# A change to a kernel

A Trainium2 kernel in raw Bass. Each change is traced through the code before it is run; then its result is given, and at the end why.

## The inputs

From the reference program:

~~~python
kernel_name = 'mk_flamingo_gated_d4_seqx_r8_2fc57e'
~~~

The reference program's inputs, by name, type and shape:

~~~text
x: float32 [4, 512, 128]
ctx_1024: float32 [4, 154, 128]
fside_Bx16xSxS2_0: float32 [4, 16, 512, 154]
mask_1x1xSxS2_ik0: int32 [1, 1, 512, 154]
g_xattn: float32 [4]
g_ffn: float32 [4]
L0_xattn_Wq: float32 [128, 128]
L0_xattn_Wk: float32 [128, 128]
L0_xattn_Wv: float32 [128, 128]
L0_xattn_Wo: float32 [128, 128]
L0_xattn_W1: float32 [512, 128]
L0_xattn_b1: float32 [512]
L0_xattn_W2: float32 [128, 512]
L0_xattn_b2: float32 [128]
L0_xattn_g1: float32 [128]
L0_xattn_be1: float32 [128]
L0_xattn_g2: float32 [128]
L0_xattn_be2: float32 [128]
L0_ffn_Wr: float32 [128, 8]
L0_ffn_W1: float32 [8, 128, 512]
L0_ffn_W3: float32 [8, 128, 512]
L0_ffn_W2: float32 [8, 512, 128]
L1_xattn_W_Q: float32 [128, 1024]
L1_xattn_W_K: float32 [128, 1024]
L1_xattn_W_V: float32 [128, 1024]
L1_xattn_W_O: float32 [1024, 128]
L1_ffn_router_w: float32 [16, 128]
L1_ffn_router_bias: float32 [16]
L1_ffn_up_proj: float32 [16, 128, 64]
L1_ffn_gate_proj: float32 [16, 128, 64]
L1_ffn_down_proj: float32 [16, 64, 128]
L1_ffn_sh_gate: float32 [128, 128]
L1_ffn_sh_up: float32 [128, 128]
L1_ffn_sh_down: float32 [128, 128]
L2_xattn_Wq: float32 [128, 128]
L2_xattn_bq: float32 [128]
L2_xattn_Wk: float32 [128, 128]
L2_xattn_bk: float32 [128]
L2_xattn_Wv: float32 [128, 128]
L2_xattn_bv: float32 [128]
L2_xattn_Wo: float32 [128, 128]
L2_xattn_bo: float32 [128]
L2_ffn_Wr: float32 [8, 128]
L2_ffn_W1: float32 [8, 128, 512]
L2_ffn_W2: float32 [8, 512, 128]
L3_xattn_Wk: float32 [128, 128]
L3_xattn_Wv: float32 [128, 128]
L3_xattn_bv: float32 [128]
L3_xattn_Wq: float32 [128, 128]
L3_xattn_bq: float32 [128]
L3_xattn_Wo: float32 [128, 128]
L3_xattn_bo: float32 [128]
L3_ffn_ln1_w: float32 [128]
L3_ffn_ln1_b: float32 [128]
L3_ffn_q_w: float32 [128, 128]
L3_ffn_q_b: float32 [128]
L3_ffn_k_w: float32 [128, 128]
L3_ffn_k_b: float32 [128]
L3_ffn_v_w: float32 [128, 128]
L3_ffn_v_b: float32 [128]
L3_ffn_o_w: float32 [128, 128]
L3_ffn_o_b: float32 [128]
L3_ffn_ln2_w: float32 [128]
L3_ffn_ln2_b: float32 [128]
L3_ffn_router_w: float32 [128, 16]
L3_ffn_fc1_w: float32 [16, 128, 512]
L3_ffn_fc1_b: float32 [16, 512]
L3_ffn_fc2_w: float32 [16, 512, 128]
L3_ffn_fc2_b: float32 [16, 128]
~~~

## The kernel

This version passes the check below. Parts that the changes do not touch are left out, as marked.

~~~python
from contextlib import ExitStack, contextmanager
import numpy as np
import concourse.bass as bass
from concourse import mybir
ALU = mybir.AluOpType
ACT = mybir.ActivationFunctionType
F32 = mybir.dt.float32
I32 = mybir.dt.int32
AX_X = mybir.AxisListType.X
P = 128
B, S, D = 4, 512, 128
NT = B * S // P
TB = S // P
S2 = 154
KM_, KR = 128, S2 - 128
H = 16
# ... lines 17 to 21 left out
LOW = -3.0e38
MASKED = -1.0e30
NOWHERE = 1.0e6
UL2 = 6
PAY = D + 2
# ... lines 27 to 58 left out
    at, cols = 0, []
# ... lines 60 to 67 left out
COLS = ["L0_xattn_g1", "L0_xattn_be1", "L2_xattn_bq", "L2_xattn_bk", "L3_xattn_bq", "L3_ffn_q_b", "L3_ffn_k_b",
# ... lines 69 to 79 left out
    def __init__(self, eng, sem, base=0):
        self.eng, self.sem, self.base, self.i, self.per, self.k = eng, sem, base, 0, 0, 0
    def done(self, ins):
        ins.then_inc(self.sem, 1)
        self.k += 1
    def wait(self):
        self.eng.wait_ge(self.sem, self.i * self.per + (self.base + self.k))
# ... lines 87 to 94 left out
        self.cleared, self.sent, self.back, self.got = 0, 0, [0, 0], 0
@contextmanager
def stage(nc, m, name):
    m.now_sems = []
    def sem(s):
        m.now_sems.append(nc.alloc_semaphore(f"{name}_{s}"))
        return m.now_sems[-1]
    yield sem
    for s in m.last_sems:
        nc.release_semaphore(s)
    m.last_sems = m.now_sems
def clear_last(m, sp):
    for s in m.last_sems:
        sp.sem_clear(s)
def ln_stats_vector(nc, dve, own, stats, tmp, src, var_ready, std_ready, std_count=1):
# ... lines 110 to 139 left out
def attention(nc, m, c):
    nm, dv, tiles, mode = c["name"], c["dv"], c["tiles"], c["mode"]
    W = dv + 1
    n = len(tiles)
    NTL = B * n
    KB = H * dv // P
    OB = 1 if dv == 8 else HG
    OH = H // OB
# ... lines 148 to 150 left out
    NZ = TB if mode == "bias" else 2
    NKM = B if mode == "causal" else 2
    VC = min(512, H * dv)
    COL = dv == 8
    with ExitStack() as ctx:
        sb = lambda s, shape: ctx.enter_context(nc.sbuf_tensor(f"{nm}_{s}", shape, F32))
        ps = lambda s, shape: ctx.enter_context(nc.psum_tensor(f"{nm}_{s}", shape, F32))
        sem = ctx.enter_context(stage(nc, m, nm))
        stats, ln = sb("stats", [P, NT, 6]), sb("ln", [P, 9, NT])
        xn, xnT = sb("xn", [P, 2, D]), sb("xnT", [P, 2, P])
        G = sb("G", [P, B, H, S2])
        Z = sb("Z", [P, NZ, H, S2])
        if mode == "bias":
            room = m.pair[:].rearrange("p a t d -> p (a t d)")[:, 0:H * S2].rearrange("p (h k) -> p h k", k=S2)
            keys_of = [sb("KM", [P, H, S2])[:], room]
        else:
            KM = Z if mode == "mask" else sb("KM", [P, NKM, H, S2])
            keys_of = [KM[:, j] for j in range(NKM)]
        Zr = sb("Zr", [P, 2, HG, RR])
        mask = sb("mask", [P, TB, S2]) if mode == "mask" else None
        mx = sb("mx", [P, 2, H])
        E, Er = sb("E", [P, 2, H, P]), sb("Er", [RR, 2, HG, P])
        KT = E[:].rearrange("p a h q -> p (a h q)")[:, 0:2 * KB * S2].rearrange("p (a j k) -> p a j k", a=2, k=S2)
        V, Vr = sb("V", [P, B, H, W]), sb("Vr", [RR, B, HG, HG * W])
        On, rin, OT = sb("On", [P, H, dv]), sb("rin", [P, H, 1]), sb("OT", [P, KB, P])
# ... lines 176 to 181 left out
        psS, psT, psO = ps("psS", [P, 2, 512]), ps("psT", [P, 2, 512]), ps("psO", [P, 2, 512])
        psM, psY = ps("psM", [P, 512]), ps("psY", [P, 512])
        own_v = sem("own_v")
        var_ready, std_ready = sem("var_ready"), sem("std_ready")
        loaded, bias_in = sem("loaded"), [sem(f"bias_in{i}") for i in range(TB if mode == "bias" else 0)]
        ctr_ready, kv_full, kv_free = sem("ctr_ready"), sem("kv_full"), sem("kv_free")
        r_full, r_free, g_full, g_free, km_ready = sem("r_full"), sem("r_free"), sem("g_full"), sem("g_free"), sem("km_ready")
        xn_ready, x_full, x_done = sem("xn_ready"), sem("x_full"), sem("x_done")
# ... lines 190 to 195 left out
        s_full, s_free, t_full, t_free = sem("s_full"), sem("s_free"), sem("t_full"), sem("t_free")
        o_full, o_free, m_full, m_free = sem("o_full"), sem("o_free"), sem("m_full"), sem("m_free")
        y_full, y_free, z_ready = sem("y_full"), sem("y_free"), sem("z_ready")
        yr_full, yr_free = (sem("yr_full"), sem("yr_free")) if mode == "causal" else (None, None)
        block = ctx.enter_context(nc.Block())
        kv_bank = [psS[:, 0], psS[:, 1], psO[:, 0], psO[:, 1]]
        r_bank = [psM[:], psY[:]]
# ... lines 203 to 213 left out
        def _(sp):
            clear_last(m, sp)
            if mode == "mask":
                sp.dma_start(maski[:], m.mask.rearrange("(i p) k -> p i k", p=P)).then_inc(loaded, 16)
            if mode == "bias":
                for i in range(TB):
                    sp.dma_start(Z[:, i], m.bias[0, :, i * P:(i + 1) * P].rearrange("h p k -> p h k")).then_inc(bias_in[i], 16)
                with sp.Fori(0, B - 1) as b:
                    for i in range(TB):
                        sp.wait_ge(t_full, At(b, i, TB).n(NTT, NTT * (NZ + 1)))
                        sp.dma_start(Z[:, i], m.bias[bass.ds(b + 1, 1), :, i * P:(i + 1) * P].rearrange(
                            "o h p k -> p (o h) k")).then_inc(bias_in[i], 16)
# ... lines 226 to 332 left out
        def _(pe):
# ... lines 334 to 398 left out
            def scores(t, g):
                w = min(GH, H - GH * g)
                hs = slice(GH * g, GH * g + w)
                if g == 0:
                    pe.wait_ge(x_done, t.n(1, 1))
                pe.wait_ge(s_free, t.n(NG, g + 1))
                last = pe.matmul(psS[:, g % 2, 0:w * S2], xnT[:, t.par],
                                 G[:, t.among(1), hs].rearrange("p o h k -> p (o h k)"), start=True, stop=mode != "causal")
                if mode == "causal":
                    last = pe.matmul(psS[:, g % 2, 0:w * S2], bqr[:],
                                     KM[:, t.among(1), hs].rearrange("p o h k -> p (o h k)"), start=False, stop=True)
                last.then_inc(s_full, 1)
            def turn_x(t):
                pe.wait_ge(xn_ready, t.n(1, 1))
                pe.wait_ge(m_free, t.n(NV, NV))
                pe.wait_ge(x_done, t.n(1, 0)) if not t.static() or t.r >= 1 else None
                pe.transpose(psM[:, 0:P], xn[:, t.par], m.ident).then_inc(x_full, 1)
# ... lines 416 to 425 left out
            def project(t):
# ... lines 427 to 449 left out
            def values(t, g):
# ... lines 451 to 505 left out
        def _(dve):
# ... lines 507 to 549 left out
            def normalise(t):
                at = t.b * TB + tiles[t.k]
                at = slice(at, at + 1) if t.static() else bass.ds(at, 1)
                src, mean, r = m.X[:, at].rearrange("p o d -> p (o d)"), ln[:, 0, at], ln[:, 1, at]
                if mode == "bias":
                    nc.vector.tensor_scalar(m.XN[:, at].rearrange("p o d -> p (o d)"), src, mean, r, ALU.subtract, ALU.mult)
                dve.wait_ge(x_full, t.n(1, 1))
                nc.vector.tensor_scalar(xn[:, t.par], src, mean, r, ALU.subtract, ALU.mult).then_inc(xn_ready, 1)
            def maxima(t, g):
                w = min(GH, H - GH * g)
                if g == 0:
                    if mode == "bias":
                        dve.wait_ge(bias_in[t.k], t.b * 16 + 16)
                    dve.wait_ge(t_full, t.n(NTT, NTT))
                    dve.wait_ge(z_ready, t.n(2 * HG, 2 * HG))
                dve.wait_ge(s_full, t.n(NG, 2 * NG + g + 1))
                nc.vector.memset(pad[:, t.k * NG + g:t.k * NG + g + 1], 0.0)
                for hh in range(w):
                    h = GH * g + hh
                    add = Z[:, t.k, h] if mode == "bias" else mask[:, t.k] if mode == "mask" else m.causal[tiles[t.k]]
# ... lines 570 to 573 left out
            def residual(t):
                at = t.b * TB + tiles[t.k]
                at = slice(at, at + 1) if t.static() else bass.ds(at, 1)
                x = m.X[:, at, :].rearrange("p o d -> p (o d)")
                dve.wait_ge(y_full, t.n(1, 2))
                if mode == "causal" and t.k == 0:
                    own.done(nc.vector.tensor_copy(ys[:], psY[:, 0:D]))
                    own.wait()
                if mode == "bias":
                    x1 = m.X1[:, at, :].rearrange("p o d -> p (o d)")
                    dve.wait_ge(xn_ready, t.n(1, 1))
                    nc.vector.tensor_tensor(x1, psY[:, 0:D], m.XN[:, at].rearrange("p o d -> p (o d)"), ALU.add
                                            ).then_inc(y_free, 1)
                else:
                    nc.vector.scalar_tensor_tensor(x, psY[:, 0:D], m.gate(c["gate"]), x, ALU.mult, ALU.add
                                                   ).then_inc(y_free, 1)
                if mode == "causal" and t.k == n - 1:
                    dve.wait_ge(yr_full, t.b + 1)
                    for i in range(2):
                        at = t.b * TB + i
                        at = slice(at, at + 1) if t.static() else bass.ds(at, 1)
                        x = m.X[:, at, :].rearrange("p o d -> p (o d)")
                        last = nc.vector.scalar_tensor_tensor(x, psY[:, 0:D], m.gate(c["gate"]), x, ALU.mult, ALU.add)
                    last.then_inc(yr_free, 1)
            def divide(t, o):
# ... lines 599 to 604 left out
                else:
                    dve.wait_ge(o_full, t.n(OB, 2 * OB + o + 1))
                    out = psO[:, bank, 0:OH * W].rearrange("p (h d) -> p h d", d=W)
                hs = slice(o * OH, (o + 1) * OH)
                own.done(nc.vector.reciprocal(rin[:, hs], out[:, :, dv:W]))
                own.wait()
                nc.vector.tensor_tensor(On[:, hs], out[:, :, 0:dv], rin[:, hs].broadcast_to([P, OH, dv]), ALU.mult
                                        ).then_inc(o_free, 1)
            def step(t):
                u, o = t + -2, t + -1
                for g in range(NG):
                    if (t + 1).exists(NTL):
                        maxima(t + 1, g)
                    if COL and g == 1 and u.exists(NTL):
                        divide(u, 0)
                    if not COL and 1 <= g <= OB and o.exists(NTL):
                        divide(o, g - 1)
                    if g == 2 and (t + 2).exists(NTL):
                        normalise(t + 2)
                    if not COL and g == 3 and u.exists(NTL):
                        residual(u)
                if COL and u.exists(NTL):
                    residual(u)
            def around(i):
                if i is not None:
                    own.loop(i, n * OB + (mode == "causal"))
# ... lines 631 to 636 stand in the diff
        ps = lambda s, shape: ctx.enter_context(nc.psum_tensor(f"{name}_{s}", shape, F32))
        sem = ctx.enter_context(stage(nc, m, name))
        stats, ln = sb("stats", [P, NT, 6]), sb("ln", [P, 9, NT])
        psT = ps("psT", [P, NT // TB, 512])
        own_v, var_ready, std_ready = sem("own_v"), sem("var_ready"), sem("std_ready")
        x_ready, t_full, xt_ready = sem("x_ready"), sem("t_full"), sem("xt_ready")
        if router:
            r = Router(nc, sb, ps, sem, m, router)
        block = ctx.enter_context(nc.Block())
        @block.sync
        def _(sp):
            clear_last(m, sp)
            if name == "L0n1":
                sp.wait_ge(m.rest_loaded, 16 * (len(KEPT) - NFIRST))
        @block.scalar
        def _(act):
            act.wait_ge(var_ready, 1)
            nc.scalar.activation(ln[:, 8], ln[:, 7], ACT.Sqrt).then_inc(std_ready, 1)
            for c in range(NT // TB if turn else 0):
                act.wait_ge(t_full, c + 1)
                dst_t = m.XT[:, c * 512:(c + 1) * 512]
                if w is None:
                    nc.scalar.copy(dst_t, psT[:, c]).then_inc(xt_ready, 1)
                else:
                    nc.scalar.activation(dst_t, psT[:, c], ACT.Identity, bias=b, scale=w).then_inc(xt_ready, 1)
            if router:
                r.scalar(act)
        @block.tensor
        def _(pe):
            for t in range(NT if turn else 0):
                pe.wait_ge(x_ready, t + 1)
                last = pe.transpose(psT[:, t // TB, (t % TB) * P:(t % TB + 1) * P], dst[:, t], m.ident)
                if t % TB == TB - 1:
                    last.then_inc(t_full, 1)
            if router:
                r.tensor(pe, xt_ready)
        @block.vector
        def _(dve):
            own = Own(dve, own_v)
            ln_stats_vector(nc, dve, own, stats, ln, src, var_ready, std_ready)
            for t in range(NT):
                nc.vector.tensor_scalar(dst[:, t], src[:, t], ln[:, 0, t:t + 1], ln[:, 1, t:t + 1], ALU.subtract, ALU.mult
                                        ).then_inc(x_ready, 1)
            if router:
                r.vector(dve, own)
class Router:
    def __init__(self, nc, sb, ps, sem, m, c):
        self.nc, self.m, self.c = nc, m, c
        E = c["E"]
# ... lines 686 to 695 left out
    def tensor(self, pe, xt_ready):
        c, m = self.c, self.m
        for t in range(NT):
            pe.wait_ge(xt_ready, t // TB + 1)
            last = pe.matmul(self.psL[:, t], m.XT[:, t * P:(t + 1) * P], c["w"], start=(t == 0), stop=(t == NT - 1),
                             skip_group_check=True)
# ... lines 702 to 713 left out
        last = nc.scalar.activation(v[:, 3], v[:, 2], ACT.Exp)
# ... lines 715 to 790 left out
            step(nc.vector.tensor_scalar(m.slot_share[:], v[:, 6:8], m.gate(c["gate"]), None, ALU.mult))
# ... lines 792 to 811 left out
        step(nc.vector.tensor_tensor(self.be[:, 2], self.be[:, 1], m.const["rows"].broadcast_to([P, NBLOCKS]), ALU.add))
        step(nc.vector.tensor_copy(m.block_rows[:], self.be[:, 2]))
    def positions(self, dve, own, step):
# ... lines 815 to 818 left out
        for k in range(ks):
            sums = self.psC[:, k, 256:256 + n].rearrange("p (t e) -> p t e", e=E)
# ... lines 821 to 834 left out
def experts(nc, m, name, c):
    EB, split, J = c["w1"].shape[0], c.get("split", 1), c["w1"].shape[2] // P
    C = NT // TB
    U = min(4, EB)
    glu = "w3" in c
    acc = c["dst"]
    with ExitStack() as ctx:
        sb = lambda s, shape: ctx.enter_context(nc.sbuf_tensor(f"{name}_{s}", shape, F32))
        ps = lambda s, shape: ctx.enter_context(nc.psum_tensor(f"{name}_{s}", shape, F32))
        sem = ctx.enter_context(stage(nc, m, name))
# ... lines 845 to 850 left out
        psY = ps("psY", [P, 2 * split, 512])
        w_in = [sem(f"w_in{u}") for u in range(U)]
        a_full, a_free, b_full, b_free = sem("a_full"), sem("a_free"), sem("b_full"), sem("b_free")
        y_full, y_free, part = sem("y_full"), sem("y_free"), sem("part")
        block = ctx.enter_context(nc.Block())
# ... lines 856 to 865 left out
        def _(sp):
            clear_last(m, sp)
            for u in range(U):
                load(sp, lambda a: a[u], u)
            if EB > U:
                with sp.Fori(0, EB // U - 1) as i:
                    for u in range(U):
                        sp.wait_ge(y_full, i * (U * C) + ((u + 1) * C + 2))
                        load(sp, lambda a: a[bass.ds(i * U + (U + u), 1)].rearrange(
                            "o p f -> p (o f)" if len(a.shape) == 3 else "o p j f -> p (o j) f"), u)
# ... lines 876 to 942 left out
                def gate(k):
                    for j in range(J):
                        x = n.take()
                        bank = j % 2 if J > 1 else k % 2
                        dve.wait_ge(a_free, x + 3)
                        dve.wait_ge(b_full, x + 1)
                        nc.vector.tensor_tensor(h[:, k % 2, j], h[:, k % 2, j], psB[:, bank], ALU.mult).then_inc(b_free, 1)
# ... lines 950 to 983 left out
    slots, results = m.slots[c["key"]], m.results[c["key"]]
    cleared, sent0, back0 = m.cleared, m.sent, list(m.back)
# ... lines 986 to 988 left out
    m.back = [back0[p] + TOT // 2 * per[p] for p in range(2)]
    with ExitStack() as ctx:
        sb = lambda s, shape: ctx.enter_context(nc.sbuf_tensor(f"{name}_{s}", shape, F32))
        ps = lambda s, shape: ctx.enter_context(nc.psum_tensor(f"{name}_{s}", shape, F32))
        sem = ctx.enter_context(stage(nc, m, name))
# ... lines 994 to 1001 left out
        psT, psA, psY = ps("psT", [P, 2, 512]), ps("psA", [P, 2, 512]), ps("psY", [P, 2, 512])
# ... lines 1003 to 1008 left out
        t_full, t_free = sem("t_full"), sem("t_free")
# ... lines 1010 to 1012 left out
        y_full, y_free, y_ready, summed = sem("y_full"), sem("y_free"), sem("y_ready"), sem("summed")
        block = ctx.enter_context(nc.Block())
# ... lines 1015 to 1138 left out
                def gate(k):
                    w = units[k][2] * P
                    for j in range(J):
                        x = n.take()
                        dve.wait_ge(a_free, x + 3)
                        dve.wait_ge(b_full, x + (2 * J + 1))
                        nc.vector.tensor_tensor(h[:, k % 2, j, 0:w], h[:, k % 2, j, 0:w], psB[:, j % 2, 0:w], ALU.mult
                                                ).then_inc(b_free, 1)
# ... lines 1147 to 1211 left out
def add_layer(nc, m, name, src, gate, w=None, b=None):
    with ExitStack() as ctx:
        own_v = ctx.enter_context(stage(nc, m, name))("own")
        block = ctx.enter_context(nc.Block())
        @block.sync
        def _(sp):
            clear_last(m, sp)
        @block.vector
        def _(dve):
            own = Own(dve, own_v)
            if w is not None:
                own.done(nc.vector.tensor_tensor(src[:], src[:], w.unsqueeze(1).broadcast_to([P, NT, D]), ALU.mult))
                own.wait()
                own.done(nc.vector.tensor_tensor(src[:], src[:], b.unsqueeze(1).broadcast_to([P, NT, D]), ALU.add))
                own.wait()
            nc.vector.scalar_tensor_tensor(m.X[:], src[:], m.gate(gate), m.X[:], ALU.mult, ALU.add)
def single_head(nc, m):
    nm, w = "L3x", m.w
    SC = 1.0 / float(np.sqrt(np.float32(D)))
    BK = B * S2
    with ExitStack() as ctx:
        sb = lambda s, shape: ctx.enter_context(nc.sbuf_tensor(f"{nm}_{s}", shape, F32))
        ps = lambda s, shape: ctx.enter_context(nc.psum_tensor(f"{nm}_{s}", shape, F32))
        sem = ctx.enter_context(stage(nc, m, nm))
        stats, ln = sb("stats", [P, NT, 6]), sb("ln", [P, 9, NT])
        xnT = sb("xnT", [P, 2, 512])
        KT, G, V, Vr = sb("KT", [P, BK]), sb("G", [P, BK]), sb("V", [P, B, D]), sb("Vr", [KR, B, D])
        bqr, nmx, nms = sb("bqr", [P, P]), sb("nmx", [P, 2, TB]), sb("nms", [P, 2, TB])
        rs, rin = sb("rs", [P, 2, TB]), sb("rin", [P, 2, TB])
        pr = sb("pr", [P, 2, TB, S2])
        PT, PTr, OT = sb("PT", [P, 512]), sb("PTr", [KR, 512]), sb("OT", [P, 512])
        psX, psS, psP, psPr = ps("psX", [P, 512]), ps("psS", [P, 2, 512]), ps("psP", [P, 512]), ps("psPr", [P, 512])
        psO, psY, psK = ps("psO", [P, 512]), ps("psY", [P, 512]), ps("psK", [P, 512])
        own_v, var_ready, std_ready = sem("own_v"), sem("var_ready"), sem("std_ready")
        b_ready, k_full, k_done, g_full, g_done, v_full, v_done = (
            sem(s) for s in ("b_ready", "k_full", "k_done", "g_full", "g_done", "v_full", "v_done"))
        xn_ready, x_full, xt_done = sem("xn_ready"), sem("x_full"), sem("xt_done")
        s_full, m_ready, e_ready, p_ready = sem("s_full"), sem("m_ready"), sem("e_ready"), sem("p_ready")
# ... lines 1250 to 1255 left out
        def _(sp):
            clear_last(m, sp)
# ... lines 1258 to 1377 left out
def self_attention(nc, m, d):
# ... lines 1379 to 1385 left out
    max_parts = nc.dram_tensor("max_parts", (B * HG, 3, HG, S), BF).ap()
    with ExitStack() as ctx0:
        VW = H * (DH + 1) + 24
# ... lines 1389 to 1459 left out
            def _(sp):
                clear_last(m, sp)
                sp.wait_ge(lo_ready, C)
                for i in range(3):
                    sp.dma_start(q_parts[i].rearrange("j p t -> p j t"), parts[:, 0, i:i + 1].broadcast_to([P, 3, NT * P])
                                 ).then_inc(stored, 16)
                sp.wait_ge(lo_ready, 2 * C)
                sp.dma_start(k_parts.rearrange("s p t -> p s t"), parts[:, 1]).then_inc(stored, 16)
                sp.wait_ge(stored, 64)
        with ExitStack() as ctx:
# ... lines 1470 to 1480 left out
            E = sb("E", [P, 2, HG, EW])
# ... lines 1482 to 1557 left out
            def _(pool):
                with pool.Fori(0, B) as i:
                    for r in range(4):
                        g = At(i, r)
                        pool.wait_ge(av_full, g.n(1, 1))
                        nc.gpsimd.tensor_copy(VG[:, g.par], V[:, bass.ds(i * TB, TB), r * HG * (DH + 1):r * HG * (DH + 1) + VW4]
                                              ).then_inc(vg_ready, 1)
            @block.tensor
            def _(pe):
# ... lines 1567 to 1573 left out
                def scores(g, h):
                    if h == 0:
                        pe.wait_ge(stack_in[g.slot], g.b * ND + ND)
                    for k, group in enumerate(SG):
                        pe.wait_ge(s_free, g.n(12, 3 * h + k + 1))
                        tiles = place(group, lambda t: (t + 1) * P)
                        for n, (t, at, wd) in enumerate(tiles):
                            pe.matmul(psS[:, k, at:at + wd], QS[0:TR, g.slot, h, t * P:(t + 1) * P], KS[0:TR, g.slot, h, 0:wd],
                                      start=(n == 0), stop=False, skip_group_check=True)
                            last = pe.matmul(psS[:, k, at + wd - P:at + wd], identb[:], trilb[:], start=False,
                                             stop=(n == len(tiles) - 1), skip_group_check=True)
                        last.then_inc(s_full, 1)
                def shifted(g, h):
                    if h == 0:
                        pe.wait_ge(max_in[g.par], g.i * 32 + 16 * (g.r // 2 + 1))
                    for k, group in enumerate(TG):
                        pe.wait_ge(t_free, g.n(12, 3 * h + k + 1))
                        tiles = place(group, lambda t: (TB - t) * P)
# ... lines 1592 to 1597 left out
                def values(g, j):
                    if j == 0:
                        pe.wait_ge(t_free, g.n(12, 15))
                        pe.wait_ge(vg_ready, g.n(1, 1))
                        pe.wait_ge(og_done, g.n(1, 1))
                    for h in range(HG):
                        last = pe.matmul(psO[32 * h:32 * h + 32, j * P:S], VG[:, g.par, j, h * (DH + 1):h * (DH + 1) + 32],
                                         E[:, g.par, h, EO[j]:EO[j] + S - j * P], start=(j == 0), stop=(j == TB - 1),
                                         skip_group_check=True)
                    if j == TB - 1:
                        last.then_inc(av_full, 1)
# ... lines 1609 to 1654 left out
            def _(act):
# ... lines 1656 to 1679 left out
                for b in range(B):
# ... lines 1681 to 1683 left out
                    nc.scalar.copy(OT[:, b % 2], psT[:, b % 2]).then_inc(ot_done, 1)
            @block.vector
            def _(dve):
# ... lines 1687 to 1690 left out
                own.wait()
                nc.vector.tensor_copy(triub[:], m.const["triu"]).then_inc(const_ready, 1)
                def maxima(g, h):
                    for k, group in enumerate(SG):
                        dve.wait_ge(s_full, g.n(12, 3 * h + k + 1))
# ... lines 1696 to 1698 left out
                def cut_maxima(g):
# ... lines 1700 to 1703 left out
                    own.wait()
                    own.done(nc.vector.tensor_copy(mparts[:, :, 0], mr[:, 0]))
                    own.wait()
                    own.done(nc.vector.tensor_tensor(mr[:, 1], mr[:, 0], mparts[:, :, 0], ALU.subtract))
                    own.wait()
                    own.done(nc.vector.tensor_copy(mparts[:, :, 1], mr[:, 1]))
                    own.wait()
                    nc.vector.tensor_tensor(mparts[:, :, 2], mr[:, 1], mparts[:, :, 1], ALU.subtract).then_inc(mp_ready, 1)
                    dve.wait_ge(mp_ready, g.n(1, 1))
                def divide(g):
# ... lines 1714 to 1716 left out
                    nc.vector.reciprocal(rin[:], out[:, :, :, DH:DH + 1]).then_inc(rin_done, 1)
                    dve.wait_ge(rin_done, g.n(1, 1))
                    rows = bass.ds(g.b * TB, TB) if not isinstance(g.b, int) else slice(g.b * TB, (g.b + 1) * TB)
# ... lines 1720 to 1733 left out
                    else:
                        own.end((NGR - 4) // 4)
                over_steps(dve, step, around)
                for b in range(B):
                    dve.wait_ge(y_full, b + 1)
                    x = m.XN[:, b * TB:(b + 1) * TB].rearrange("p t d -> p (t d)")
                    nc.vector.tensor_tensor(x, x, psS[:, b % 2], ALU.add).then_inc(y_done, 1)
def stage_list(nc, m, d, upto):
    w = m.w
    def share(E, split):
        return lambda i, U, u, q, t: m.comb[:, t, bass.ds(i * (U * split) + (u * split + q), 1)]
    attention(nc, m, dict(name="L0", dv=8, tiles=range(TB), mode="bias", gate=0, clear=["L0"],
                          wq=w["L0_xattn_Wq"][:], wk=w["L0_xattn_Wk"][:], wv=w["L0_xattn_Wv"][:],
                          wo=w["L0_xattn_Wo"][:].unsqueeze(1)))
    norm_transpose(nc, m, "L0n1", m.X1, m.XN, m.col("L0_xattn_g1"), m.col("L0_xattn_be1"))
    experts(nc, m, "L0h", dict(w1=d["L0_xattn_W1"].unsqueeze(0), w2=d["L0_xattn_W2"].unsqueeze(0), act=ACT.Gelu,
                               b1=d["L0_xattn_b1"].unsqueeze(0), b2=lambda i, U, u: m.row("L0_xattn_b2"),
                               dst=m.X1, share=lambda *a: m.ones[:, 0:1]))
    norm_transpose(nc, m, "L0n2", m.X1, m.XN, turn=False)
    add_layer(nc, m, "L0a", m.XN, 0, m.wide("L0_xattn_g2"), m.wide("L0_xattn_be2"))
    if upto == 0: return
    norm_transpose(nc, m, "L0r", m.X, m.XN, router=dict(E=8, kind="L0", w=w["L0_ffn_Wr"][:], gate=4, comb=m.comb[:, :, 0:8]))
# ... lines 1756 to 1764 stand in the diff
                               dst=m.X, share=lambda *a: m.gate(5)))
    experts(nc, m, "L1f", dict(w1=d["L1_ffn_gate_proj"], w3=d["L1_ffn_up_proj"], w2=d["L1_ffn_down_proj"], act=ACT.Silu,
                               dst=m.X, share=share(16, 2), split=2))
    if upto == 3: return
    attention(nc, m, dict(name="L2", dv=8, tiles=[2, 3], mode="causal", gate=2, clear=[],
                          wq=w["L2_xattn_Wq"][:], wk=w["L2_xattn_Wk"][:], wv=w["L2_xattn_Wv"][:],
                          wo=w["L2_xattn_Wo"][:].unsqueeze(1)))
    if upto == 4: return
    norm_transpose(nc, m, "L2r", m.X, m.XN, router=dict(E=8, kind="L2", w=w["L2_ffn_Wr"][:], gate=6, comb=m.comb[:, :, 0:8]))
    routed_experts(nc, m, "L2f", dict(w1=d["L2_ffn_W1"], w2=d["L2_ffn_W2"], act=ACT.Silu, rows=m.XN,
                                      U=UL2, chunks=[BT], blocks=NBLOCKS, key="L2"))
    if upto == 5: return
    single_head(nc, m)
    if upto == 6: return
    norm_transpose(nc, m, "L3n0", m.X, m.XN, turn=False)
    norm_transpose(nc, m, "L3n1", m.XN, m.X1, m.col("L3_ffn_ln1_w"), m.col("L3_ffn_ln1_b"))
    self_attention(nc, m, d)
    norm_transpose(nc, m, "L3r", m.XN, m.X1, m.col("L3_ffn_ln2_w"), m.col("L3_ffn_ln2_b"),
                   router=dict(E=16, kind="L3", w=w["L3_ffn_router_w"][:], gate=7, comb=m.comb[:]))
    add_layer(nc, m, "L3a", m.XN, 7)
    routed_experts(nc, m, "L3f", dict(w1=d["L3_ffn_fc1_w"], w2=d["L3_ffn_fc2_w"], b1=d["L3_ffn_fc1_b"], b2=d["L3_ffn_fc2_b"],
                                      act=ACT.Gelu, rows=m.X1, scale=m.col("L3_ffn_ln2_w"), bias=m.col("L3_ffn_ln2_b"),
                                      U=8, chunks=[2], key="L3"))
# ... lines 1788 to 1826 left out
def setup(nc, ctx, m, d):
# ... lines 1828 to 1840 left out
    rows, cols = sb("rows", [P, len(ROWS), D]), sb("cols", [P, len(COLS)])
# ... lines 1842 to 1850 left out
    m.block_rows = ctx.enter_context(nc.sbuf_tensor("block_rows", [P, NBLOCKS], I32))
    m.slots = {k: nc.dram_tensor("slots" + k, (n, PAY), F32).ap()
               for k, n in (("L0", 8 * CAP0), ("L2", NBLOCKS * BLOCK), ("L3", 16 * CAP3))}
    m.results = {k: nc.dram_tensor("results" + k, (2 * NT * P, D), F32).ap() for k in m.slots}
# ... lines 1855 to 1858 left out
    m.zeroed = ctx.enter_context(nc.semaphore("zeroed"))
    m.empty_ready = ctx.enter_context(nc.semaphore("empty_ready"))
    m.w = {}
    for k in KEPT:
        shape = list(d[k].shape)
# ... lines 1864 to 1866 left out
    loaded, gates_in = ctx.enter_context(nc.semaphore("loaded")), ctx.enter_context(nc.semaphore("gates_in"))
# ... lines 1868 to 1888 left out
        def _(dve):
            nc.vector.memset(m.empty[:, :, 0:D], 0.0).then_inc(m.empty_ready, 1)
            nc.vector.memset(m.empty[:, :, D:D + 1], NOWHERE).then_inc(m.empty_ready, 1)
            nc.vector.memset(m.empty[:, :, D + 1:PAY], 0.0).then_inc(m.empty_ready, 1)
        @block.scalar
        def _(act):
            act.dma_start(gates[:, 0:4], d["g_xattn"].broadcast_to([P, 4])).then_inc(gates_in, 16)
            act.dma_start(gates[:, 4:8], d["g_ffn"].broadcast_to([P, 4])).then_inc(gates_in, 16)
            act.wait_ge(gates_in, 32)
            nc.scalar.activation(gates[:], gates[:], ACT.Tanh).then_inc(tanh_done, 1)
            act.wait_ge(tanh_done, 1)
# ... lines 1900 to 1909 left out
            def _(sp):
                sp.dma_start(out.rearrange("t p d -> p t d"), res[:]).then_inc(stored, 16)
                sp.wait_ge(stored, 16)
# ... lines 1913 to 1929 left out
~~~

## The check

Each version is built for the chip and then run in the instruction-level simulator with its race detector on. The run must end, and the outputs must be finite and agree with the reference within bounds. A version can fail by a data race, a semaphore race, a deadlock, NaN or inf, wrong values, a read of memory that it has not written, or a refusal by the build. The simulator fills memory that was never written with NaN and refuses most reads of bytes that still belong to an earlier tile. The race detector takes semaphore waits and drains, with what follows from them, as order. Queue order serves between TensorE's matmuls and transposes, except in the row-tile case below; on another engine it does not order a compute instruction's write after an earlier compute instruction's read, whatever the distance. It also counts as data races, when nothing orders them, two engines on one PSUM bank and 32-partition quadrant, reads included; two matmuls from different row tiles of one tiling mode into one bank and quadrant; and two Pool instructions in which different Q7 cores both read or both write the same 16 partitions, the cores being counted from each operand's start partition. A wait on an engine's compute instruction covers its earlier compute instructions. Most reads of SBUF or PSUM bytes last written under another tensor's name are refused, padding included.

## Change 1, to the kernel above

~~~diff
--- before.py
+++ after.py
@@ -631,6 +631,326 @@
                 else:
                     own.end(B - 2)
             over_steps(dve, step, around)
+def wide_attention(nc, m, c):
+    nm, gate = c["name"], c["gate"]
+    DV, KM, KB = 64, S2 - 32, 8
+    NU = NT // 2
+    SIGN = -0.125
+    with ExitStack() as ctx:
+        sb = lambda s, shape: ctx.enter_context(nc.sbuf_tensor(f"{nm}_{s}", shape, F32))
+        ps = lambda s, shape: ctx.enter_context(nc.psum_tensor(f"{nm}_{s}", shape, F32))
+        sem = ctx.enter_context(stage(nc, m, nm))
+        stats, ln = sb("stats", [P, NT, 6]), sb("ln", [P, 9, NT])
+        xn, xnT = sb("xn", [P, 2, D]), sb("xnT", [P, 2, 2 * P])
+        G = sb("G", [P, B, H, S2])
+        Z = sb("Z", [P, 2, H, S2])
+        KT = Z[:].rearrange("p a h k -> p (a h k)").rearrange("p (j k) -> p j k", j=KB)
+        Er = sb("Er", [P, 2, 4, P])
+        PT, PTr = sb("PT", [P, 2, H, 2 * P]), sb("PTr", [P, 2, 4, 2 * P])
+        OT = sb("OT", [P, 2, KB, 2 * P])
+        V = m.pair[:].rearrange("p a t d -> p (a t d)").rearrange("p (b f) -> p b f", b=B)
+        Vr = m.XN[:].rearrange("p t d -> p (t d)")[:, 0:B * 256].rearrange("p (b f) -> p b f", b=B)
+        mask = sb("mask", [P, TB, S2])
+        maski = ctx.enter_context(nc.sbuf_tensor(f"{nm}_maski", [P, TB, S2], I32))
+        nmx, sums, rin = sb("nmx", [P, 2, H]), sb("sums", [P, 2, H]), sb("rin", [P, 2, H])
+        psS, psT, psO = ps("psS", [P, 2, 512]), ps("psT", [P, 2, 512]), ps("psO", [P, 2, 512])
+        psM, psY = ps("psM", [P, 512]), ps("psY", [P, 512])
+        own_v = sem("own_v")
+        var_ready, std_ready, loaded = sem("var_ready"), sem("std_ready"), sem("loaded")
+        k_full, k_done, v_in, v_out = sem("k_full"), sem("k_done"), sem("v_in"), sem("v_out")
+        r_in, r_out, g_in, g_out0, g_out1 = sem("r_in"), sem("r_out"), sem("g_in"), sem("g_out0"), sem("g_out1")
+        xn_ready, x_full, x_done = sem("xn_ready"), sem("x_full"), sem("x_done")
+        s_full, reduced, exp_done, rin_done, norm_done = (
+            sem("s_full"), sem("reduced"), sem("exp_done"), sem("rin_done"), sem("norm_done"))
+        t_full, t_free, o_full, o_free = sem("t_full"), sem("t_free"), sem("o_full"), sem("o_free")
+        y_full, y_free = sem("y_full"), sem("y_free")
+        block = ctx.enter_context(nc.Block())
+        kv_bank = [psS[:, 0], psS[:, 1], psO[:, 0], psO[:, 1]]
+        r_bank = [psM, psY]
+        g_bank = [psT, psO]
+        wk, wv, wq, wo = c["wk"], c["wv"], c["wq"], c["wo"]
+        ctx_all = m.ctxT[:].rearrange("p b k -> p (b k)")
+        NG3 = 6
+        heads3 = lambda g: slice(3 * g, min(3 * g + 3, H))
+        G3 = 3
+        @block.sync
+        def _(sp):
+            clear_last(m, sp)
+            sp.dma_start(maski[:], m.mask.rearrange("(i p) k -> p i k", p=P)).then_inc(loaded, 16)
+        @block.gpsimd
+        def _(pool):
+            for key in c["clear"]:
+                pool.wait_ge(m.empty_ready, 3)
+                table = m.slots[key]
+                r = table.shape[0] // P
+                pool.dma_start(table.rearrange("(p r) d -> p r d", p=P), m.empty[:].broadcast_to([P, r, PAY])).then_inc(m.zeroed, 16)
+                m.cleared += 1
+                for k, done in enumerate(m.returned):
+                    half = m.results[key][k * NT * P:(k + 1) * NT * P].rearrange("(p r) d -> p r d", p=P)
+                    pool.dma_start(half, m.empty[:, :, 0:D].broadcast_to([P, NT, D])).then_inc(done, 16)
+                    m.back[k] += 1
+            for t in range(NT):
+                pool.wait_ge(rin_done, t + 1)
+                if t >= 2:
+                    pool.wait_ge(t_full, 5 * (t - 2) + 5)
+                for g in range(4):
+                    h = slice(4 * g, 4 * g + 4)
+                    a, r0 = g // 2, 2 * (g % 2)
+                    r = rin[:, t % 2, h]
+                    zz = Z[:, t % 2, h, 0:KM]
+                    nc.gpsimd.tensor_tensor(zz, zz, r.unsqueeze(2).broadcast_to([P, 4, KM]), ALU.mult).then_inc(norm_done, 1)
+                    for q in range(2):
+                        er = Er[:, t % 2, 2 * a + q].rearrange("p (r k) -> p r k", k=32)[:, r0:r0 + 2]
+                        zr = Z[:, t % 2, 4 * g + q:4 * g + q + 3:2, KM:S2]
+                        rr = rin[:, t % 2, 4 * g + q:4 * g + q + 3:2]
+                        nc.gpsimd.tensor_tensor(er, zr, rr.unsqueeze(2).broadcast_to([P, 2, 32]), ALU.mult).then_inc(norm_done, 1)
+        @block.tensor
+        def _(pe):
+            for j in range(KB):
+                for f in range(2):
+                    n = 2 * j + f
+                    if n >= 4:
+                        pe.wait_ge(k_done, n - 3)
+                    pe.matmul(kv_bank[n % 4][:, 0:2 * S2], wk[:, j * P:(j + 1) * P], ctx_all[:, f * 2 * S2:(f + 1) * 2 * S2],
+                              start=True, stop=True).then_inc(k_full, 1)
+            for b in range(B):
+                for j in range(2):
+                    n = 2 * b + j
+                    if n < 4:
+                        pe.wait_ge(k_done, 13 + n)
+                    else:
+                        pe.wait_ge(v_out, n - 3)
+                    pe.matmul(kv_bank[n % 4][0:KM, :], m.ctxT[:, b, 0:KM], wv[:, j * 512:(j + 1) * 512], start=True, stop=True
+                              ).then_inc(v_in, 1)
+                if b >= 2:
+                    pe.wait_ge(r_out, b - 1)
+                for r in range(4):
+                    cols = wv.rearrange("p (a r f) -> p a r f", a=2, r=4)[:, :, r]
+                    last = pe.matmul(r_bank[b % 2][32 * r:32 * r + 32, 0:256].rearrange("p (a f) -> p a f", a=2), m.ctxT[:, b, KM:S2], cols,
+                                     start=True, stop=True, skip_group_check=True)
+                last.then_inc(r_in, 1)
+            pe.wait_ge(v_out, 2 * B)
+            pe.wait_ge(k_done, 2 * KB)
+            for b in range(B):
+                for g in range(G3):
+                    n = G3 * b + g
+                    if n >= 2:
+                        pe.wait_ge(g_out0, n - 1)
+                        pe.wait_ge(g_out1, n - 1)
+                    js = range(3 * g, min(3 * g + 3, KB))
+                    for j in js:
+                        for a in range(2):
+                            at = (j - js[0]) * S2
+                            last = pe.matmul(g_bank[n % 2][:, a, at:at + S2], wq[64 * a:64 * a + 64, j],
+                                             KT[64 * a:64 * a + 64, j, b * S2:(b + 1) * S2],
+                                             start=(j == js[0]), stop=(j == js[-1]), skip_group_check=True)
+                    last.then_inc(g_in, 1)
+            pe.wait_ge(r_out, B)
+            pe.wait_ge(g_out0, G3 * B)
+            pe.wait_ge(g_out1, G3 * B)
+            def turn_x(u):
+                pe.wait_ge(xn_ready, u + 1)
+                if u >= 1:
+                    pe.wait_ge(x_done, u)
+                for i in range(2):
+                    last = pe.transpose(psM[:, i * P:(i + 1) * P], xn[:, i], m.ident)
+                last.then_inc(x_full, 1)
+            def scores(t, g):
+                if g == 0 and t % 2 == 0:
+                    pe.wait_ge(x_done, t // 2 + 1)
+                n = NG3 * t + g
+                if n >= 2:
+                    pe.wait_ge(reduced, n - 1)
+                hs = heads3(g)
+                w = hs.stop - hs.start
+                pe.matmul(psS[:, n % 2, 0:w * S2], xnT[:, (t // 2) % 2, (t % 2) * P:(t % 2 + 1) * P],
+                          G[:, t // TB, hs].rearrange("p h k -> p (h k)"), start=True, stop=True).then_inc(s_full, 1)
+            def turn_probs(t, k):
+                n = 5 * t + k
+                pe.wait_ge(norm_done, 12 * t + (3 * k + 1 if k < 4 else 12))
+                if n >= 2:
+                    pe.wait_ge(t_free, n - 1)
+                for j in range(4):
+                    if k < 4:
+                        last = pe.transpose(psT[0:KM, n % 2, j * P:(j + 1) * P], Z[:, t % 2, 4 * k + j, 0:KM], m.ident)
+                    else:
+                        last = pe.transpose(psT[:, n % 2, j * P:(j + 1) * P], Er[:, t % 2, j], m.ident)
+                last.then_inc(t_full, 1)
+            def values(u, half):
+                b = u // 2
+                pe.wait_ge(t_free, 10 * u + 10)
+                n = 4 * u + 2 * half
+                if n >= 2:
+                    pe.wait_ge(o_free, n)
+                for q in (2 * half, 2 * half + 1):
+                    for a in range(2):
+                        for p in range(2):
+                            h = 8 * a + 2 * q + p
+                            pe.matmul(psO[64 * p:64 * p + 64, q % 2, 256 * a:256 * a + 256], V[0:KM, b, h * DV:(h + 1) * DV],
+                                      PT[0:KM, u % 2, h], start=(a == 0), stop=False, skip_group_check=True)
+                for q in (2 * half, 2 * half + 1):
+                    rows = slice(32 * q, 32 * q + 32)
+                    for a in range(2):
+                        for p in range(2):
+                            last = pe.matmul(psO[64 * p:64 * p + 64, q % 2, 256 * a:256 * a + 256],
+                                             Vr[rows, b, (2 * a + p) * DV:(2 * a + p + 1) * DV],
+                                             PTr[rows, u % 2, 2 * a + p], start=False, stop=(a == 1), skip_group_check=True)
+                    last.then_inc(o_full, 1)
+            def project(t):
+                u = t // 2
+                pe.wait_ge(o_free, 4 * u + 4)
+                if t >= 2:
+                    pe.wait_ge(y_free, t - 1)
+                for j in range(KB):
+                    last = pe.matmul(psY[:, (t % 2) * D:(t % 2 + 1) * D], OT[:, u % 2, j, (t % 2) * P:(t % 2 + 1) * P], wo[:, j],
+                                     start=(j == 0), stop=(j == KB - 1), skip_group_check=True)
+                last.then_inc(y_full, 1)
+            turn_x(0)
+            for s in range(NT + 8):
+                t, x, y, v = s, s - 2, s - 6, s - 4
+                if s % 2 == 0 and s + 2 < NT:
+                    turn_x(s // 2 + 1)
+                for g in range(NG3):
+                    k = {0: 0, 1: 1, 2: 2, 4: 3}.get(g)
+                    if k is not None and 0 <= x < NT:
+                        turn_probs(x, k)
+                    if t < NT:
+                        scores(t, g)
+                    if g == 1 and 0 <= v < NT:
+                        values(v // 2, v % 2)
+                    if g == 3 and 0 <= y < NT:
+                        project(y)
+                if 0 <= x < NT:
+                    turn_probs(x, 4)
+        @block.scalar
+        def _(act):
+            for n in range(2 * KB):
+                act.wait_ge(k_full, n + 1)
+                j, f = divmod(n, 2)
+                nc.scalar.mul(KT[:, j, f * 2 * S2:(f + 1) * 2 * S2], kv_bank[n % 4][:, 0:2 * S2], SIGN).then_inc(k_done, 1)
+            act.wait_ge(var_ready, 1)
+            nc.scalar.activation(ln[:, 8], ln[:, 7], ACT.Sqrt).then_inc(std_ready, 1)
+            for n in range(2 * B):
+                act.wait_ge(v_in, n + 1)
+                b, j = divmod(n, 2)
+                nc.scalar.copy(V[0:KM, b, j * 512:(j + 1) * 512], kv_bank[n % 4][0:KM, :]).then_inc(v_out, 1)
+            for b in range(B):
+                for g in range(G3):
+                    n = G3 * b + g
+                    w = min(3, KB - 3 * g)
+                    act.wait_ge(g_in, n + 1)
+                    nc.scalar.copy(G[:, b].rearrange("p (j a) k -> p j a k", a=2)[:, 3 * g:3 * g + w, 0],
+                                   g_bank[n % 2][:, 0, 0:w * S2].rearrange("p (j k) -> p j k", k=S2)).then_inc(g_out0, 1)
+            def turned_x(u):
+                act.wait_ge(x_full, u + 1)
+                if u >= 2:
+                    act.wait_ge(s_full, NG3 * 2 * (u - 1))
+                nc.scalar.copy(xnT[:, u % 2], psM[:, 0:2 * P]).then_inc(x_done, 1)
+            turned_x(0)
+            for s in range(NT + 8):
+                t, v = s, s - 4
+                if s % 2 == 0 and s + 2 < NT:
+                    turned_x(s // 2 + 1)
+                for g in range(NG3):
+                    if t < NT:
+                        if g == 0 and t >= 2:
+                            act.wait_ge(rin_done, t - 1)
+                        act.wait_ge(reduced, NG3 * t + g + 1)
+                        hs = heads3(g)
+                        for h in range(hs.start, hs.stop):
+                            last = nc.scalar.activation(Z[:, t % 2, h], Z[:, t % 2, h], ACT.Exp, scale=-1.0,
+                                                        bias=nmx[:, t % 2, h:h + 1], accum_out=sums[:, t % 2, h:h + 1])
+                        if g == NG3 - 1:
+                            last.then_inc(exp_done, 1)
+                    if g in (2, 4) and 0 <= v < NT:
+                        u = v // 2
+                        n = 4 * u + 2 * (v % 2) + (g == 4)
+                        act.wait_ge(o_full, n + 1)
+                        if u >= 2:
+                            act.wait_ge(y_full, 2 * (u - 2) + 2)
+                        q = n % 4
+                        nc.scalar.copy(OT[:, u % 2].rearrange("p (a q) f -> p a q f", a=2)[:, :, q],
+                                       psO[:, q % 2].rearrange("p (a f) -> p a f", a=2)).then_inc(o_free, 1)
+        @block.vector
+        def _(dve):
+            own = Own(dve, own_v)
+            dve.wait_ge(loaded, 16)
+            own.done(nc.vector.tensor_copy(mask[:], maski[:]))
+            own.wait()
+            own.done(nc.vector.tensor_scalar(mask[:], mask[:], 0.0, -MASKED, ALU.is_equal, ALU.mult))
+            ln_stats_vector(nc, dve, own, stats, ln, m.X, var_ready, std_ready)
+            def normalise(u):
+                if u >= 1:
+                    dve.wait_ge(x_full, u)
+                for i in range(2):
+                    t = 2 * u + i
+                    last = nc.vector.tensor_scalar(xn[:, i], m.X[:, t], ln[:, 0, t:t + 1], ln[:, 1, t:t + 1],
+                                                   ALU.subtract, ALU.mult)
+                last.then_inc(xn_ready, 1)
+            normalise(0)
+            for b in range(B):
+                dve.wait_ge(r_in, b + 1)
+                nc.vector.tensor_copy(Vr[:, b], r_bank[b % 2][:, 0:256]).then_inc(r_out, 1)
+            for b in range(B):
+                for g in range(G3):
+                    n = G3 * b + g
+                    w = min(3, KB - 3 * g)
+                    dve.wait_ge(g_in, n + 1)
+                    nc.vector.tensor_copy(G[:, b].rearrange("p (j a) k -> p j a k", a=2)[:, 3 * g:3 * g + w, 1],
+                                          g_bank[n % 2][:, 1, 0:w * S2].rearrange("p (j k) -> p j k", k=S2)).then_inc(g_out1, 1)
+            def reduce(t, g):
+                if t >= 2:
+                    if g == 0:
+                        dve.wait_ge(exp_done, t - 1)
+                    last_k = min((3 * g + 2) // 4, 3)
+                    dve.wait_ge(t_full, 5 * (t - 2) + last_k + 1)
+                    dve.wait_ge(norm_done, 12 * (t - 2) + 3 * last_k + 3)
+                n = NG3 * t + g
+                dve.wait_ge(s_full, n + 1)
+                hs = heads3(g)
+                for h in range(hs.start, hs.stop):
+                    at = (h - hs.start) * S2
+                    last = nc.vector.tensor_tensor_reduce(Z[:, t % 2, h], psS[:, n % 2, at:at + S2], mask[:, t % TB], 1.0, -LOW,
+                                                          ALU.add, ALU.min, nmx[:, t % 2, h:h + 1])
+                last.then_inc(reduced, 1)
+            def invert(t):
+                dve.wait_ge(exp_done, t + 1)
+                if t >= 2:
+                    dve.wait_ge(norm_done, 12 * (t - 1))
+                nc.vector.reciprocal(rin[:, t % 2], sums[:, t % 2]).then_inc(rin_done, 1)
+            def keep_probs(t, k):
+                u = t // 2
+                n = 5 * t + k
+                if k == 0 and u >= 2:
+                    dve.wait_ge(o_full, 4 * (u - 2) + 4)
+                dve.wait_ge(t_full, n + 1)
+                cols = slice((t % 2) * P, (t % 2 + 1) * P)
+                if k < 4:
+                    last = nc.vector.tensor_copy(PT[0:KM, u % 2, 4 * k:4 * k + 4, cols],
+                                                 psT[0:KM, n % 2].rearrange("p (h q) -> p h q", h=4))
+                else:
+                    last = nc.vector.tensor_copy(PTr[:, u % 2, :, cols], psT[:, n % 2].rearrange("p (h q) -> p h q", h=4))
+                last.then_inc(t_free, 1)
+            def residual(t):
+                dve.wait_ge(y_full, t + 1)
+                nc.vector.scalar_tensor_tensor(m.X[:, t], psY[:, (t % 2) * D:(t % 2 + 1) * D], m.gate(gate), m.X[:, t],
+                                               ALU.mult, ALU.add).then_inc(y_free, 1)
+            for s in range(NT + 8):
+                t, x, y = s, s - 2, s - 6
+                if 0 <= t - 1 < NT:
+                    invert(t - 1)
+                if s % 2 == 0 and s + 2 < NT:
+                    normalise(s // 2 + 1)
+                for g in range(NG3):
+                    k = {0: 0, 1: 1, 2: 2, 4: 3}.get(g)
+                    if k is not None and 0 <= x < NT:
+                        keep_probs(x, k)
+                    if t < NT:
+                        reduce(t, g)
+                    if g == 4 and 0 <= y < NT:
+                        residual(y)
+                if 0 <= x < NT:
+                    keep_probs(x, 4)
 def norm_transpose(nc, m, name, src, dst, w=None, b=None, router=None, turn=True):
     with ExitStack() as ctx:
         sb = lambda s, shape: ctx.enter_context(nc.sbuf_tensor(f"{name}_{s}", shape, F32))
@@ -1756,9 +2076,9 @@
     routed_experts(nc, m, "L0f", dict(w1=d["L0_ffn_W1"], w3=d["L0_ffn_W3"], w2=d["L0_ffn_W2"], act=ACT.Silu, rows=m.XN,
                                       U=4, chunks=[3, 2], key="L0"))
     if upto == 1: return
-    attention(nc, m, dict(name="L1", dv=64, tiles=range(TB), mode="mask", gate=1, clear=["L2", "L3"],
-                          wq=w["L1_xattn_W_Q"][:], wk=w["L1_xattn_W_K"][:], wv=w["L1_xattn_W_V"][:],
-                          wo=w["L1_xattn_W_O"][:]))
+    wide_attention(nc, m, dict(name="L1", gate=1, clear=["L2", "L3"],
+                               wq=w["L1_xattn_W_Q"][:], wk=w["L1_xattn_W_K"][:], wv=w["L1_xattn_W_V"][:],
+                               wo=w["L1_xattn_W_O"][:]))
     if upto == 2: return
     norm_transpose(nc, m, "L1r", m.X, m.XN, router=dict(E=16, kind="L1", w=w["L1_ffn_router_w"][:], gate=5, comb=m.comb[:]))
     experts(nc, m, "L1s", dict(w1=d["L1_ffn_sh_gate"], w3=d["L1_ffn_sh_up"], w2=d["L1_ffn_sh_down"], act=ACT.Silu,
~~~

### Trace

1. The diff, hunk by hunk.
 - A new `wide_attention` declares SBUF tiles G, Z (KT is a view of it), Er, PT, PTr, OT and mask. V lies in `m.pair` and Vr in `m.XN`. PSUM is psS, psT, psO (two banks each), psM and psY (one bank each).
 - sync loads the mask; Pool clears tables and normalises probabilities (`norm_done`).
 - TensorE makes K, V, Vr and G, then runs `turn_x`, `scores`, `turn_probs`, `values`, `project` over 24 steps.
 - ScalarE evacuates, takes exps, fills OT (`o_free`). VectorE runs `reduce`, `invert`, `keep_probs`, `residual`.
 - The last hunk makes L1 call it in place of `attention`.

2. Sizes. PSUM: 2+2+2+1+1 = 8 banks, exactly the eight that the Trainium skill gives. KT: 2·16·154 = 4928 = 8·616, and 616 = B·S2. Vr: 4·256 = 1024 ≤ 16·128. The large new SBUF tiles, PT 8192 and OT 4096 floats, stand against the old E 4096 and V 4160 with Vr and the rest; there is no growth. The layout of wq lies in omitted lines.

3. Set-up banks. K uses psS and psO in rotation, with `pe.wait_ge(k_done, n - 3)`. V for n<4 waits `k_done` 13+n, so the last K reader of that bank is done; n=4 waits `v_out` 1. Vr alternates psM and psY, b=2 waiting `r_out` 1. G sends a=0 and a=1 (row tiles 0 and 64) into different banks of `g_bank`. n=2 waits both `g_out0` and `g_out1` at 1. ScalarE reads bank 0 and VectorE bank 1. The drains `v_out` 8, `r_out` 4 and `g_out` 12 precede the main loop. These banks close.

4. Does the first write of Z overtake reads of KT? `reduce(0,0)` waits `s_full` 1, an increment from a matmul later than every G matmul, so it covers them. Closed.

5. Signs. KT is scaled by −0.125, mask is 1e30 where hidden, MIN gives −max, and Exp with `scale=-1.0` and bias nmx gives exp(s − max). Correct.

6. Probabilities. Pool makes 3 increments per group, 12 per tile. `turn_probs(t,k)` waits 12t+3k+1, the zz product, or 12t+12 for Er. `reduce(t,g)` at t=2, g=4 has last_k = min(14//4,3) = 3: `t_full` 4 and `norm_done` 12, so heads 12–14 are free of both readers. nmx waits `exp_done` t−1, sums waits `rin_done` t−1, rin waits `norm_done` 12(t−1), Er waits `t_full` 5(t−2)+5. Each is the tile two back. Er indices agree: head 4g+q+2i gives block 2a+q and row group 2(g%2)+i, while `values` reads rows 32q of block 2a+p for head 8a+2q+p. Pool operands all start at partition 0, so cores keep their own partitions.

7. `values`. The first matmul in each bank and partition half has start, a=1 finds clear bits and overwrites, and Vr adds. Row tiles 32q: q=0 and q=2 share bank 0. Can they run together? Half 1 waits `o_free` 4u+2, so q=0 was read first. Closed. The K=122 matmuls use the full row mode, not another tile of the 32-row mode.

8. Deadlock. At step s, `turn_probs(s-2,k)` precedes `scores(s,g)`, and VectorE's `keep_probs` precedes `reduce` in the same slots. `values(u,0)` at s=2u+4 needs `t_free` 10u+10, made at the end of step 2u+3. `project(2u)` at 2u+6 needs `o_free` 4u+4 from step 2u+5. The OT copy for u at 2u+4 needs `y_full` 2u−2 from step 2u+3. No cycle appears.

9. psY. `project(t)` writes `psY[:, (t % 2) * D:(t % 2 + 1) * D]` after `pe.wait_ge(y_free, t - 1)`, that is after `residual(t-2)`. The halves for t and t−1 lie in one 2 KiB bank, since psY is [P, 512] fp32. Is `residual(t-1)`, VectorE reading that bank on all four quadrants, ordered before `project(t)`? The `y_free` count itself does not order it, so another wait must.

10. Middle trip, s=10, t=4. `residual(3)` sits on VectorE at step 9, g=4. TensorE at step 10, g=2 runs `turn_probs(8,2)`, waiting `t_free` 5·8+1 = 41, which is `keep_probs(8,0)` of VectorE's step 10. That lies after `residual(3)`, so the wait covers it. `project(4)` comes at g=3. This closes every s with s−2 < 16, so s ≤ 17 and t ≤ 11.

11. s=18, t=12: no `turn_probs` exists. `values(7,0)` at g=1 waits `t_free` 80, which is `keep_probs(15,4)` at the end of VectorE's step 17, after `residual(11)` at g=4. Still ordered.

12. s=19, t=13: `residual(12)` is at VectorE's step 18. TensorE's waits before `project(13)` are `t_free` 80 (step 17), `o_free` 30 (ScalarE), `o_free` 28 and `y_free` 12. The last counts residuals 0 to 11. Do the ScalarE increments carry order from `residual(12)`? Their copies wait `o_full` and `y_full` (12 for the first, 10 for the second), both TensorE increments, so no. `project(13)` is not ordered after `residual(12)`. In the other direction, `residual(12)` waits only `y_full` 13, the end of `project(12)`.

13. Last trips. `project(15)` at s=21 follows `project(14)` on TensorE with no other instruction between. It waits `o_free` 32, already met by `project(14)`, and `y_free` 14, which is `residual(13)`. `residual(14)` starts on `y_full` 15, the moment `project(14)` ends, when TensorE is also free to write the other half of the bank. The same gap exists for `project(14)` against `residual(13)`. The Trainium skill says a TensorE write and a VectorE read in one bank and quadrant collide even at disjoint columns.

14. Remaining places. psM: `turn_x(u)` waits `x_done` u, ScalarE's read. psS alternates by n with `reduced` n−1. psT alternates with `t_free` n−1. xnT waits `s_full` 12(u−1), xn waits `x_full` u. OT and PT wait on the pair two back. All close.

15. Weighing. Operands, counts and arithmetic hold where printed, and nothing points to a refusal or a hang. The fault is the tail of psY: two tiles share one bank while the wait reaches back two tiles, and the accidental cover through `t_free` ends once the probability transposes end. No wait orders `project(13)` to `project(15)` against the preceding residual, on any schedule. The forecast is a data race, a PSUM bank conflict between TensorE and VectorE.

Verdict before the run: it fails with a data race (chance of passing: 6 in 100).

### Result

The version failed with a data race.

~~~text
PsumBankConflict: PSUM bank conflict (core 0): PE WRITE(L1_psY) and the earlier DVE READ(L1_psY) both use PSUM bank 7, partitions 0-31, and nothing orders them: the earlier instruction is DVE instruction #1724 and engine PE is only synchronized with DVE instructions through #1723.
Prior Instruction I-7883 : DVE TensorScalarPtr wait:S[L1_y_full]>=13 out=[dt.float32@X_set+1536:[[2048, 128], [1, 128]]] in=[dt.float32@L1_psY_set:[[512, 128], [1, 128]], dt.float32@gates_set+1:[[8, 128], [1, 1]], dt.float32@X_set+1536:[[2048, 128], [1, 128]]] op0=AluOpType.mult reverse0=False op1=AluOpType.add reverse1=False apply_transpose=False is_tensor_scalar_addr=False is_scalar_tensor_tensor=True is_tensor_tensor_scan=False negate_second_output=False  update:S[L1_y_free]++1
Current Instruction I-6436 :  PE Matmult wait:S[L1_y_free]>=12 out=[dt.float32@L1_psY_set+128:[[512, 128], [1, 128]]] in=[dt.float32@w_L1_xattn_W_O_set:[[1024, 128], [1, 128]], dt.float32@L1_OT_set+128:[[4096, 128], [1, 128]]] start_tensor_calc=True stop_tensor_calc=False tile_size=(128, 128) tile_position=(0, 0) 
~~~

## Trying a fix

Steps 9, 12 and 13 found this. I-7883 is `residual(12)` (`L1_y_full` 13), DVE #1724; I-6436 is the first matmul of `project(13)`, whose `L1_y_free` 12 reaches only `residual(11)`, #1723. Both use bank 7. `project(t)` has to wait for `residual(t - 1)`, at count t.

~~~diff
--- before.py
+++ after.py
@@ -800,6 +800,6 @@
                 u = t // 2
                 pe.wait_ge(o_free, 4 * u + 4)
-                if t >= 2:
-                    pe.wait_ge(y_free, t - 1)
+                if t >= 1:
+                    pe.wait_ge(y_free, t)
                 for j in range(KB):
                     last = pe.matmul(psY[:, (t % 2) * D:(t % 2 + 1) * D], OT[:, u % 2, j, (t % 2) * P:(t % 2 + 1) * P], wo[:, j],
~~~

Count t of `y_free` is reached only when `residual(t - 1)` has read the bank, so every `project` follows the preceding read, the tail included. The new risk is a deadlock: `residual(t - 1)` stands at step t+5, slot 4, and needs only TensorE work of step t+5 or earlier, while `project(t)` stands at step t+6, so no cycle forms. No space changes. A hidden second fault remains possible, though the other banks appear closed. Chance of passing: 88 in 100.

The patched version passed the check.

The run confirms the repair in build and simulator; the patched version was not run on a chip. It cures the fault. In this schedule the wait adds order only for `project(13)` to `project(15)`, giving up their overlap with the preceding residual. The printed code shows no other place to mend. The try's "reaches only `residual(11)`, #1723" is false in its number: `residual(11)` comes earlier, and #1723 is `keep_probs(15, 4)`, reached through `t_free` 80.

## Why change 1 failed

Two engines on one PSUM bank and quadrant conflict when nothing orders their accesses, even at disjoint columns; the rule comes from the message and the Trainium skill's PSUM page. Before the change these lines did not exist: L1 ran `attention`.

A chip would be at risk too: the skill says such an overlap raises `PSUM_COLLISION` and mostly gives the reader wrong data. How often `project(15)` and `residual(14)` would overlap there was not run.

The trace in hindsight. The forecast was right. Step 12 decided it, and steps 9 to 11 had found why the earlier trips are covered.

One wording is loose: steps 9 and 13 speak of halves of the bank, but with D = 128 each tile takes a quarter of the 512 columns, which changes nothing in the argument. Step 2's judgement of space rested partly on left-out lines, and it left the layout of wq open; the patched version, whose only change is the `y_free` wait, settles both as far as build and simulator go. It also bears out, in the simulator, the closings in steps 3, 4, 6, 7, 8 and 14, and the signs of step 5. The further unordered pairs of step 13 are removed by the same new wait.

To carry over. When two engines use one PSUM bank and 32-partition quadrant, even in separate columns, check that waits, direct or through other instructions, order each pair of their accesses one way or the other, and trace the loop's last trips, where waits made for other stages no longer supply that order.
